# A change to a kernel

A Trainium2 kernel in raw Bass. Each change is traced through the code before it is run; then its result is given, and at the end why.

## The inputs

From the reference program:

~~~python
kernel_name = 'mk_prb_d1_jaxref_r4_4b6281'
~~~

The reference program's inputs, by name, type and shape:

~~~text
L0_attn_hidden_states: float32 [1, 2048, 512]
L0_attn_in_proj_w: float32 [2048, 512]
L0_attn_conv_w: float32 [1024, 4]
L0_attn_conv_b: float32 [1024]
L0_attn_x_proj_w: float32 [64, 1024]
L0_attn_dt_proj_w: float32 [1024, 32]
L0_attn_dt_proj_b: float32 [1024]
L0_attn_A: float32 [1024, 16]
L0_attn_D: float32 [1024]
L0_attn_out_proj_w: float32 [512, 1024]
L0_ffn_gate_w: float32 [64, 512]
L0_ffn_w_gate: float32 [64, 512, 352]
L0_ffn_w_up: float32 [64, 512, 352]
L0_ffn_w_down: float32 [64, 352, 512]
L0_ffn_sw_gate: float32 [512, 704]
L0_ffn_sw_up: float32 [512, 704]
L0_ffn_sw_down: float32 [704, 512]
~~~

## The kernel

This version passes the check below. Parts that the changes do not touch are left out, as marked.

~~~python
from contextlib import ExitStack
import concourse.bass as bass
from concourse import mybir
F32 = mybir.dt.float32
I32 = mybir.dt.int32
U32 = mybir.dt.uint32
F32R = mybir.dt.float32r
ALU = mybir.AluOpType
ACT = mybir.ActivationFunctionType
AX = mybir.AxisListType.X
P = 128
T, H = 2048, 512
KH = H // P
CH = 512
NCH = T // CH
TJ = CH // P
DI, NS, RANK, TAPS = 1024, 16, 32, 4
ND = DI // P
STEPS = NCH * ND
E, TOPK, CAP, I = 64, 6, 64, 352
NP = E // 2
# ... lines 22 to 25 left out
XS = H + E
ROWS = T + CAP
GS = 2
NG = NS // GS
EPS = 1e-5
HD = P // 2
NB = 4
DB = P // NB
NM = NS // NB
JD = 4
# ... lines 36 to 41 left out
def stage1(nc, io, keep):
    with ExitStack() as ctx:
        def sb(name, shape, dt=F32):
            return ctx.enter_context(nc.sbuf_tensor(name, shape, dt))
        def ps(name, shape):
            return ctx.enter_context(nc.psum_tensor(name, shape, F32))
        def sem(name):
            return ctx.enter_context(nc.semaphore(name))
        ssm, ident, gidx, sidx = keep["ssm"], keep["ident"], keep["gidx"], keep["sidx"]
        x, win, tile_in = keep["diag"], keep["C"], keep["tile_in"]
# ... lines 52 to 104 left out
        s_xT, s_xnT = sem("xT_in_psum"), sem("xnT_ready")
# ... lines 106 to 113 left out
        s_zps, s_sz, s_szs = sem("gate_in_psum"), sem("silu_gate_ready"), [sem(f"silu_gate_stored{b}") for b in range(2)]
# ... lines 115 to 125 left out
        xn_v = io["xn_d"][0:T, :].rearrange("(c j p) h -> c p j h", p=P, j=TJ)
        block = ctx.enter_context(nc.Block())
        @block.sync
        def _(sp):
# ... lines 130 to 143 left out
            sp.dma_start(io["xn_d"][T:ROWS, :], zero[0:CAP, :]).then_inc(s_zd, 16)
            def clear_sums(n):
                rows = slice(n * P, (n + 1) * P)
                sp.dma_start(io["moe_a"][rows, :], zero[:, 0:H]).then_inc(s_zd, 16)
                sp.dma_start(io["moe_b"][rows, :], zero[:, 0:H]).then_inc(s_zd, 16)
            def store_gates(c, tiles):
                for d in tiles:
                    sp.wait_ge(s_sz, ND * c + d + 1)
                    sp.dma_start(io["sz_d"][ND * c + d], sz[:, d % 2, :]).then_inc(s_szs[d % 2], 16)
            for c in range(NCH):
# ... lines 154 to 157 left out
                if c == NCH - 1:
                    tile_in.load_gate(sp, 0)
                store_gates(c, range(ND // 2))
                if c == NCH - 1:
                    sp.wait_ge(s_val, NCH)
                    tile_in.load_up(sp, 0)
# ... lines 164 to 168 left out
                sp.dma_start(io["xt_d"][0:STEPS].rearrange("(c d) p t -> c p d t", d=ND)[c], xt[:, :, :]).then_inc(s_xts, 16)
                sp.wait_ge(s_ssm, c + 1)
                for h in range(2):
                    own = slice(c * CH + h * CH // 2, c * CH + (h + 1) * CH // 2)
                    sp.dma_start(io["ts_d"][c][:, h * CH // 2:(h + 1) * CH // 2], ssm[E * h:E * h + RANK, :]).then_inc(s_bcs, 16)
                    sp.dma_start(io["bc_d"][:, own], ssm[E * h + RANK:E * h + E, :]).then_inc(s_bcs, 16)
# ... lines 175 to 178 left out
                    for n in range((NCH - 1) * PER_CHUNK, T // P):
                        clear_sums(n)
                if c == NCH - 2:
                    sp.dma_start(keep["A"][:, :, :], io["A"]).then_inc(keep["s_par"], 16)
# ... lines 183 to 190 stand in the diff
            sp.wait_ge(s_xns, 16 * NCH)
            sp.wait_ge(s_xts, 16 * NCH)
            sp.wait_ge(s_xTs, 16 * NCH)
            sp.wait_ge(s_bcs, 64 * NCH)
        @block.gpsimd
        def _(pool):
            pool.memset(zero[:, :], 0.0).then_inc(s_z, 1)
            pool.memset(ident[:, :], 0.0).then_inc(s_ident, 1)
            pool.memset(mhalf[:, :], -0.5).then_inc(s_const, 1)
            pool.wait_ge(s_ident, 1)
            pool.affine_select(out=ident[:, :], in_=ident[:, :], compare_op=ALU.not_equal, fill=1.0, base=0,
# ... lines 202 to 211 left out
            def w_lo(c, n):
                half, d = order[n]
                tile = d if half == "x" else ND + d
# ... lines 215 to 219 left out
            def first_diagonals(k):
                pool.wait_ge(s_bt, 1)
                pool.wait_ge(s_xn, 2 * TJ)
                pool.tensor_tensor(diag[:, k, :].rearrange("p (a r) -> p a r", a=ND), sel[:, :].unsqueeze(1).to_broadcast([P, ND, HD]),
                                   BT[:, k * ND:k * ND + ND].unsqueeze(2).to_broadcast([P, ND, HD]), ALU.mult).then_inc(keep["s_diag"], 1)
            rstds(0)
            pool.tensor_tensor(sel[:, :], ident[:, 0:P // 2], ident[:, P // 2:P], ALU.add).then_inc(keep["s_sel"], 1)
            pool.wait_ge(keep["s_sel"], 2)
            pool.tensor_tensor(sel4[:, :], sel[:, 0:DB], sel[:, DB:HD], ALU.add).then_inc(keep["s_sel"], 1)
# ... lines 229 to 238 left out
        def _(dve):
# ... lines 240 to 260 left out
            def ln_norm(c):
# ... lines 262 to 264 left out
                for j in range(TJ):
                    dve.tensor_scalar(xs[:, j, 0:H], x[:, c * TJ + j, :],
                                      mv[:, j, 0:1], rstd[:, j:j + 1], ALU.subtract, ALU.mult).then_inc(s_xn, 1)
# ... lines 268 to 281 left out
            def scores(c):
# ... lines 283 to 287 left out
                dve.tensor_tensor(xs[:, :, H:XS], ex[:, :, :], rs[:, :].unsqueeze(2).to_broadcast([P, TJ, E]), ALU.mult).then_inc(s_sc, 1)
# ... lines 289 to 296 left out
            def ranks(c):
# ... lines 298 to 305 left out
                dve.tensor_tensor(val[:, :, :], chosen[:, :, :],
                                  tio[:, c * TJ:c * TJ + TJ].unsqueeze(2).to_broadcast([P, TJ, E]), ALU.mult).then_inc(s_val, 1)
# ... lines 308 to 360 left out
            dve.tensor_copy(lid2[:, 0:CAP], lidx[0:NP, :]).then_inc(s_lid, 1)
            dve.tensor_copy(lid2[:, CAP:2 * CAP], lidx[NP:E, :]).then_inc(s_lid, 1)
            dve.wait_ge(s_lps2, 1)
            dve.tensor_copy(gidx[:, 0:NP], pL_gather).then_inc(s_idx, 1)
            dve.tensor_copy(gidx[:, NP:], pL_gather[:, 0:1]).then_inc(s_idx, 1)
# ... lines 366 to 369 left out
        def _(act):
            act.wait_ge(s_w, 64)
            def w_hi(c, n):
# ... lines 373 to 375 left out
                half, d = order[n]
# ... lines 377 to 379 left out
                act.activation(wp[0][:, n % 2, :], win[:, tile, :], ACT.Copy).then_inc(s_whi, 1)
            def take_xT(c):
                act.wait_ge(s_xT, c + 1)
                if c > 0:
                    act.wait_ge(s_xTs, 16 * c)
                act.activation(xnT[:, :, :], pT[:, :, :], ACT.Copy).then_inc(s_xnT, 1)
                act.activation(xp[0][:, c % 2, :, :], pT[:, :, :], ACT.Copy).then_inc(s_xhi, 1)
            def first_tap(c, d):
# ... lines 388 to 390 left out
                act.activation(xt[:, d, :], pIn[bank["x", d]][:, :], ACT.Identity, bias=cb[:, d:d + 1],
                               scale=cw[:, d, TAPS - 1:TAPS]).then_inc(s_acc, 1)
# ... lines 393 to 395 left out
            def silu_gate(c, d):
# ... lines 397 to 400 left out
                act.activation(sz[:, d % 2, :], pIn[bank["gate", d]][:, :], ACT.Silu).then_inc(s_sz, 1)
            def take_V(c):
# ... lines 403 to 405 left out
                act.activation(V[:, CAP:], pV, ACT.Copy).then_inc(s_V, 1)
            def take_BT(c):
                act.wait_ge(s_btps, c + 1)
                act.activation(BT[:, c * BTC:c * BTC + BTC].rearrange("p (j n) -> p j n", j=JD),
                               pT[:, 0, 0:JD * E].rearrange("p (j e) -> p j e", j=JD)[:, :, RANK:RANK + NS], ACT.Copy).then_inc(s_bt, 1)
# ... lines 411 to 413 left out
            for c in range(NCH):
                act.wait_ge(s_conv, ND * c + ND)
                act.activation(xr[:, :, 0:TAPS - 1], xr[:, :, CH:CH + TAPS - 1], ACT.Copy).then_inc(s_halo, 1)
# ... lines 417 to 421 left out
                act.activation(lT[:, :], pL[:, 0:CH // 2], ACT.Copy).then_inc(s_lT, 1)
# ... lines 423 to 458 left out
                act.activation(ssm[:, :], pL[:, 0:CH // 2], ACT.Copy).then_inc(s_ssm, 1)
            take_BT(NCH - 1)
        @block.tensor
        def _(pe):
            pe.wait_ge(s_ident, 2)
            def turn_x(c):
# ... lines 465 to 472 left out
                ins.then_inc(s_xT, 1)
            def token_halves(c, w, src, kinds, s_each, s_done):
                for k in range(kinds):
                    if s_each is not None:
                        pe.wait_ge(s_each, kinds * c + (k + 1))
                    for h in range(2):
                        ins = pe.matmul(pL[E * h:E * h + E, 0:CH // 2], w[:, k, :], src[:, k, h * CH // 2:(h + 1) * CH // 2],
                                        start=k == 0, stop=k == kinds - 1, skip_group_check=True)
                ins.then_inc(s_done, 1)
            def in_proj(c, n):
                half, d = order[n]
                if 2 * ND * c + n >= 2:
                    was, e = order[n - 2]
                    pe.wait_ge(s_sz if was == "gate" else s_acc, ND * (c if n >= 2 else c - 1) + (e + 1))
                pe.wait_ge(s_wlo, 2 * ND * c + (n + 1))
                parts = [(p, q, k) for p, q in ((1, 0), (0, 1), (0, 0)) for k in range(KH)]
# ... lines 489 to 491 left out
                ins.then_inc(s_in if half == "x" else s_zps, 1)
            def turn_BC(c):
# ... lines 494 to 496 left out
                for j in range(JD):
                    for h in range(2):
                        r = slice(E * h, E * h + E)
                        ins = pe.matmul(pT[r, 0, j * E:j * E + E], ssm[r, j * HD:j * HD + HD], ident[r, r],
                                        start=True, stop=True)
                ins.then_inc(s_btps, 1)
            def turn_logits(c):
# ... lines 504 to 506 left out
                for j in range(TJ):
                    r = slice(E * (j // 2), E * (j // 2) + E)
                    ins = pe.transpose(lg[:, j, :], lT[r, (j % 2) * P:(j % 2 + 1) * P], ident[r, r])
# ... lines 510 to 512 left out
            def turn_ranks(c):
                pe.wait_ge(s_val, c + 1)
                for j in range(TJ):
                    ins = pe.transpose(pV[:, j * P:(j + 1) * P], val[:, j, :], ident[:, :])
# ... lines 517 to 519 left out
            for c in range(NCH):
# ... lines 521 to 525 left out
                token_halves(c, wgate, xnT, KH, None, s_lps)
# ... lines 527 to 540 left out
            pe.wait_ge(s_sz, ND * NCH)
            pe.wait_ge(s_lid, 2)
            pe.transpose(pL_gather, lid2[:, :], ident[0:NP, 0:NP])
            pe.transpose(pL_scatter, lidx[:, :], ident[0:E, 0:E]).then_inc(s_lps2, 1)
def stage2(nc, io, keep):
    with ExitStack() as ctx:
        def sb(name, shape, dt=F32):
            return ctx.enter_context(nc.sbuf_tensor(name, shape, dt))
        def ps(name, shape):
            return ctx.enter_context(nc.psum_tensor(name, shape, F32))
        def sem(name):
            return ctx.enter_context(nc.semaphore(name))
# ... lines 553 to 577 stand in the diff
        hT = sb("expert_h_T", [P, len(IK), P])
        wsc = sb("score_of_slot", [P, STEPS + 2])
        gi = sb("gather_rows", [P, 2], I32)
        pB = ps("p_dBx", [P, 2, GS * CH])
        pY = ps("p_y", [P, CH])
# ... lines 583 to 595 stand in the diff
        s_xTps, s_xT, s_gps, s_ups, s_sg, s_hh, s_hTps, s_hT, s_yps, s_yo = (
            sem("tokensT_in_psum"), sem("tokensT_ready"),
# ... lines 598 to 604 stand in the diff
        def _(sp):
            sp.sem_inc(s_gst, 32)
            sp.sem_inc(s_sz, 16)
            def load_wd(i):
                for m, (at, k) in enumerate(IK):
                    sp.dma_start(wd[0:k, :, m, :], io["w_down"][i][:, at:at + k, :].rearrange("a p h -> p a h")).then_inc(s_wd, 16)
            def spread_dt(n):
                sp.wait_ge(s_dt, n + 1)
                for b in range(NB):
# ... lines 614 to 629 stand in the diff
                else:
                    sp.dma_start(wg[:, :, :, :].rearrange("p a k i -> p (a k i)"), io["sw_gate"]).then_inc(keep["s_w3"], 16)
                sp.wait_ge(s_hc, NG * ND * c + 5)
                if c + 1 < NCH:
                    load_C(sp, c + 1, d)
                elif d < 1:
                    load_xT(sp, d)
                sp.wait_ge(s_dA, NG * i + 1)
                spread_dt(i + 1)
                sp.wait_ge(s_g, i + 1)
                sp.dma_start(sz[:, :], io["sz_d"][i]).then_inc(s_sz, 16)
                sp.dma_start(io["g_d"][i], gb[:, 1 - i % 2, :]).then_inc(s_gst, 16)
                sp.wait_ge(s_ups, i + 2)
                if i + 1 < STEPS:
                    tile_in.load_up(sp, i + 1)
                else:
# ... lines 646 to 652 stand in the diff
                load_wd(i + 1)
            sp.wait_ge(s_g, STEPS + 1)
            sp.dma_start(io["g_d"][STEPS], gb[:, 1, :]).then_inc(s_gst, 16)
            sp.wait_ge(s_dtr, 16 * NB * (NB - 1) * (STEPS + 1))
        @block.gpsimd
        def _(pool):
            pool.memset(yo[:, :, :], 0.0).then_inc(s_yz, 1)
            for t in (hh[:, :], wsc[:, :], sz[:, :], hc[0], hc[1]):
                pool.memset(t, 0.0).then_inc(s_c0, 1)
            pool.iota(si[:, :, :], [[0, 2], [0, 2]], base=T, channel_multiplier=1).then_inc(s_si, 1)
            pool.wait_ge(s_yz, 1)
            for half in range(2):
                own = slice(half * CAP // 2, (half + 1) * CAP // 2)
                pool.dma_start(io["moe_a"][T:ROWS, :][own, :], yo[own, 0, :]).then_inc(s_sa, 16)
                pool.dma_start(io["moe_b"][T:ROWS, :][own, :], yo[own, 0, :]).then_inc(s_sb, 16)
            def gather(n, u):
# ... lines 669 to 676 stand in the diff
                pool.wait_ge(s_sb, 16 * n + 32)
                if not last:
                    for a in range(2):
                        at = n + NP * a
                        col = sidx[:, at:at + 1] if isinstance(n, int) else sidx[:, bass.ds(at, 1)]
                        pool.tensor_copy(si[:, 1 - u, a:a + 1], col).then_inc(s_si, 1)
                pool.wait_ge(s_si, 2 * n + (1 if last else 3))
                pool.sem_inc(s_past, 1)
                for a, (acc, s_s) in enumerate(((io["moe_a"], s_sa), (io["moe_b"], s_sb))):
                    pool.indirect_dma_start(acc, bass.IndirectOffsetOnAxis(ap=si[:, u, a:a + 1].bitcast(U32), axis=0),
                                            yo[CAP * a:CAP * a + CAP, u, :], None, compute_op=ALU.add).then_inc(s_s, 16)
            gather(0, 0)
            with pool.Fori(0, NCH // 2) as cc:
                for cp in range(2):
                    c = 2 * cc + cp
                    with pool.Fori(0, ND // 2) as j:
                        for u in range(2):
                            i = ND * c + (2 * j + u)
                            pool.wait_ge(s_C, 32 * ND * c + 32 * ND)
                            for g in range(NG):
                                m, b, q = g // NB, g % NB, g % NBUF
                                pool.wait_ge(s_sum, 2 * i + (m + 1))
                                pool.wait_ge(s_scan, NG * i + (g + 5))
                                pool.tensor_tensor(hc[m][:, b, :, :], hb[:, q, :, :],
                                                   Cb[:, NM * cp + GS * m:NM * cp + GS * m + GS, :], ALU.mult).then_inc(s_hc, 1)
                                if g == GATHER_AT:
                                    pool.wait_ge(s_xT, i + 1)
# ... lines 704 to 709 left out
        def _(dve):
            dve.sem_inc(s_scan, 4)
            for t in (carry[:, :, :], hb[:, :, :, CH - 1], pY[:, :], pG[:, :]):
                dve.memset(t, 0.0).then_inc(s_c0, 1)
            dve.wait_ge(s_par, 48)
            def next_dt(n):
                dve.wait_ge(s_zl, n + 1)
                dve.tensor_tensor(dts[:, :], pM[:, :], zl[:, :], ALU.add).then_inc(s_dt, 1)
            def next_dtx(n, u):
                dve.wait_ge(s_xa, 16 * n + 16)
# ... lines 720 to 726 stand in the diff
                dve.wait_ge(s_sum, 2 * n + 2)
                dve.tensor_tensor(gb[:, u, :], pY[:, :], sz[:, :], ALU.mult).then_inc(s_g, 1)
            next_dt(0)
            next_dtx(0, 0)
            dve.wait_ge(s_c0, CLEARED)
            dve.sem_inc(s_hc, 4)
            dve.sem_inc(s_hh, 1)
            with dve.Fori(0, NCH) as c:
                with dve.Fori(0, ND // 2) as j:
                    for u in range(2):
                        i = ND * c + (2 * j + u)
                        for g in range(NG):
# ... lines 739 to 745 stand in the diff
                                    hb[:, g % NBUF, s, :], dA[:, g % NBUF, s, :],
                                    pB[:, g % 2, :].rearrange("p (t s) -> p s t", s=GS)[:, s, :],
                                    carry[:, bass.ds(i, 1), n:n + 1].rearrange("p a b -> p (a b)"), ALU.mult, ALU.add)
                            ins.then_inc(s_scan, 1)
# ... lines 750 to 754 left out
                            if g == HH_AT:
                                dve.wait_ge(s_sg, i + 1)
                                dve.wait_ge(s_hTps, i + 1)
                                dve.tensor_tensor(hh[:, :], sg[:, :], pG[:, 0:I], ALU.mult).then_inc(s_hg, 1)
                            if g == HH_AT + 1:
                                dve.wait_ge(s_ups, i + 2)
                                dve.wait_ge(s_hg, i + 1)
                                dve.tensor_tensor(hh[:, :], hh[:, :], pU[:, 0:I], ALU.mult).then_inc(s_hh, 1)
            gate(STEPS, 1)
        @block.scalar
        def _(act):
            act.preload_act_table_set("natural_log_exp_and_others")
            act.wait_ge(s_par, 48)
            def softplus_parts(n, d):
                act.wait_ge(s_dtps, n + 1)
                b = dtb[:, d:d + 1] if isinstance(d, int) else dtb[:, bass.ds(d, 1)]
                act.activation(zl[:, :], pM[:, :], ACT.Abs, bias=b).then_inc(s_za, 1)
                act.wait_ge(s_za, n + 1)
                act.sem_inc(s_past, 1)
                act.activation(pM[:, :], pM[:, :], ACT.Relu, bias=b).then_inc(s_zr, 1)
                act.activation(zl[:, :], zl[:, :], ACT.Exp, scale=-1.0).then_inc(s_ze, 1)
# ... lines 776 to 779 left out
            def dt_blocks(n, u, used):
                act.wait_ge(s_dt, n + 1)
                if used is not None:
                    act.wait_ge(s_dA, used)
                for b in range(NB):
# ... lines 785 to 795 stand in the diff
                act.wait_ge(s_sa, 16 * n + 16)
                act.wait_ge(s_sb, 16 * n + 16)
                act.activation(yo[:, u, :], pG[:, :], ACT.Copy, scale=col).then_inc(s_yo, 1)
            def take_hT(n):
                act.wait_ge(s_hTps, n + 1)
# ... lines 801 to 809 stand in the diff
            def steps(c, cp, j):
                    for u in range(2):
                        i = ND * c + (2 * j + u)
                        d = 2 * j + u
                        act.wait_ge(s_dtc, i + 1)
                        act.wait_ge(s_dtr, 16 * NB * (NB - 1) * i + 16 * NB * (NB - 1))
                        for g in range(NG):
                            q, b = g % NBUF, g % NB
                            row, at = (i + (ND - 1), g + NG - NBUF) if g < NBUF else (i + ND, g - NBUF)
                            act.wait_ge(s_scan, NG * i + (g + 1))
                            act.activation(carry[:, bass.ds(row, 1), GS * at:GS * at + GS].rearrange("p a b -> p (a b)"),
                                           hb[:, q, :, CH - 1], ACT.Copy).then_inc(s_cry, 1)
                            for s in range(GS):
# ... lines 823 to 834 stand in the diff
                                softplus_log(i + 1)
                            if g == SILU_AT:
                                act.wait_ge(s_gps, i + 2)
                                act.activation(sg[:, :], pG[:, 0:I], ACT.Exp, scale=-1.0).then_inc(s_se, 1)
                            if g == SILU_AT + 1:
                                take_hT(i)
                                act.wait_ge(s_se, 2 * i + 1)
                                act.activation(sg[:, :], sg[:, :], ACT.Ln, bias=1.0).then_inc(s_se, 1)
                                act.wait_ge(s_se, 2 * i + 2)
                                act.activation(sg[:, :], sg[:, :], ACT.Exp, scale=-1.0).then_inc(s_sg, 1)
# ... lines 845 to 858 stand in the diff
                        steps(2 * cc + cp, cp, j)
            weight_outputs(STEPS, 0)
            take_hT(STEPS)
            weight_outputs(STEPS + 1, 1)
        @block.tensor
        def _(pe):
# ... lines 865 to 878 stand in the diff
            def dtx_T(n):
                pe.wait_ge(s_dtx, n + 1)
                for j in range(JD):
                    ins = pe.transpose(pM[:, j * P:(j + 1) * P], dtx[:, j * P:(j + 1) * P], ident[:, :])
                ins.then_inc(s_dxTps, 1)
            def gate_or_up(pX, w, ks, s_done):
                for k in ks:
                    for a in range(2):
                        r = slice(CAP * a, CAP * a + CAP)
                        ins = pe.matmul(pX[r, 0:I], xgT[:, k, r], w[:, a, k, :], start=k == 0, stop=k == KH - 1)
                if KH - 1 in ks:
                    ins.then_inc(s_done, 1)
            def transpose_h(n):
                pe.wait_ge(s_hh, n + 1)
                for m, (at, k) in enumerate(IK):
                    ins = pe.transpose(pU[0:k, m * P:(m + 1) * P], hh[:, at:at + k], ident[:, :])
                ins.then_inc(s_hTps, 1)
            def down(n):
                pe.wait_ge(s_hT, n + 1)
                pe.wait_ge(s_wd, 16 * len(IK) * (n + 1))
                for m, (at, k) in enumerate(IK):
                    for a in range(2):
# ... lines 901 to 907 stand in the diff
                out = pB[:, g % 2, :].rearrange("p (i j r s) -> p i j s r", i=2, j=JD, s=GS)
                for j in range(JD):
                    for half in range(2):
# ... lines 911 to 926 stand in the diff
                    for b in range(NB):
# ... lines 928 to 972 stand in the diff
            down(STEPS)
def stage3(nc, io, keep):
    with ExitStack() as ctx:
        def sb(name, shape, dt=F32):
            return ctx.enter_context(nc.sbuf_tensor(name, shape, dt))
        def ps(name, shape):
            return ctx.enter_context(nc.psum_tensor(name, shape, F32))
        def sem(name):
            return ctx.enter_context(nc.semaphore(name))
        xT = keep["C"]
        swg, swu = (w[:, :, :, :].rearrange("p a k i -> p (a k i)").rearrange("p (k i) -> p k i", i=ISH)
                    for w in (keep["tile_in"].wg, keep["tile_in"].wu))
        swd_rows = sb("sw_down_rows", [P, TJ, H])
        swd = [swd_rows[:, m, :] for m in range(TJ)] + [keep["diag"][:, ND + NI + m, :] for m in range(NI - TJ)]
        wo = sb("w_out", [P, ND, H])
        gc = keep["diag"][:, 0:ND, :]
        wp = [sb(f"sw_parts_{n}", [P, 2, 2, KH, P], F32R) for n in ("hi", "lo")]
        xhi, xlo = sb("xT_hi", [P, KH, CH], F32R), sb("xT_lo", [P, KH, CH], F32R)
        xc = keep["C"]
        ma, mb = sb("moe_part_a", [P, TJ, H]), sb("moe_part_b", [P, TJ, H])
# ... lines 993 to 995 left out
        pG = [ps(f"p_shared_g{b}", [P, CH]) for b in range(2)]
        pU = [ps(f"p_shared_u{b}", [P, CH]) for b in range(2)]
        pO = [ps(f"p_out{b}", [P, H]) for b in range(TJ)]
# ... lines 999 to 1014 left out
        block = ctx.enter_context(nc.Block())
        @block.sync
        def _(sp):
# ... lines 1018 to 1025 left out
            for b in range(2):
                sp.sem_inc(s_st[b], 16)
            with sp.Fori(0, NCH) as c:
# ... lines 1029 to 1033 left out
                sp.dma_start(xc[:, bass.ds(TJ * c, TJ), :], x_v[c]).then_inc(s_xc, 16)
# ... lines 1035 to 1042 left out
        def _(pool):
            pool.sem_inc(s_base, 1)
            def residuals(c):
# ... lines 1046 to 1048 left out
                own = slice(TJ * c, TJ * c + TJ) if isinstance(c, int) else bass.ds(TJ * c, TJ)
                pool.tensor_tensor(xc[:, own, :], xc[:, own, :], ma[:, :, :], ALU.add).then_inc(s_base, 1)
            with pool.Fori(0, NCH - 1) as c:
                residuals(c)
                pool.wait_ge(s_xhi, c + 2)
                pool.tensor_tensor(xlo[:, :, :], xT[:, bass.ds(KH * c + KH, KH), :], xhi[:, :, :], ALU.subtract).then_inc(s_xlo, 1)
            residuals(NCH - 1)
        @block.vector
        def _(dve):
            dve.sem_inc(s_res, 1)
            dve.sem_inc(s_hs, 2)
            dve.wait_ge(s_xhi, 1)
            dve.tensor_tensor(xlo[:, :, :], xT[:, 0:KH, :], xhi[:, :, :], ALU.subtract).then_inc(s_xlo, 1)
# ... lines 1062 to 1073 left out
            with dve.Fori(0, NCH) as c:
                for m, n in enumerate(rows):
                    dve.wait_ge(s_sg, NI * c + (m + 1))
                    dve.tensor_tensor(hs[0:n, m, :], sg[0:n, m % 2, :], pU[m % 2][0:n, :], ALU.mult).then_inc(s_hs, 1)
# ... lines 1078 to 1083 left out
                for j in range(TJ):
# ... lines 1085 to 1089 left out
                    dve.tensor_tensor(res[:, j % 2, :], xc[:, bass.ds(TJ * c + j, 1), :].rearrange("p a h -> p (a h)"), pO[j][:, :], ALU.add).then_inc(s_res, 1)
        @block.scalar
        def _(act):
            def x_hi(c):
                own = slice(0, KH) if isinstance(c, int) else bass.ds(KH * c, KH)
                if not isinstance(c, int):
                    act.wait_ge(keep["s_xT3"], 16 * NCH)
                act.activation(xhi[:, :, :], xT[:, own, :], ACT.Copy).then_inc(s_xhi, 1)
# ... lines 1098 to 1100 left out
            def w_hi(m):
                for a, w in enumerate((swg, swu)):
                    act.activation(wp[0][:, m % 2, a, :, 0:rows[m]], w[:, :, m * P:m * P + rows[m]], ACT.Copy).then_inc(s_whi, 1)
            w_hi(0)
            w_hi(1)
            def silus(c):
                for m, n in enumerate(rows):
                    act.wait_ge(s_gu, NI * c + (m + 1))
                    act.wait_ge(s_hs, NI * c + (m + 1))
                    act.activation(sg[0:n, m % 2, :], pG[m % 2][0:n, :], ACT.Silu).then_inc(s_sg, 1)
# ... lines 1111 to 1113 left out
            def k_hi(c, k):
# ... lines 1115 to 1119 left out
                for a, src in enumerate(tiles[k][:2]):
                    act.activation(kp[0][0:tiles[k][2], k % 2, a, :], src, ACT.Copy).then_inc(s_khi, 1)
# ... lines 1122 to 1124 left out
            with act.Fori(0, NCH - 1) as c:
# ... lines 1126 to 1134 left out
        def _(pe):
            pe.sem_inc(s_kused, 2)
            with pe.Fori(0, NCH) as c:
                pe.wait_ge(s_xlo, c + 1)
                pe.sem_inc(s_past, 1)
                for m, n in enumerate(rows):
                    pe.wait_ge(s_wlo, 2 * NI * c + (2 * m + 2))
                    pe.wait_ge(s_hs, NI * c + (m + 1))
                    pe.sem_inc(s_past, 1)
                    for pX, a in ((pG, 0), (pU, 1)):
                        parts = [(w, x, k) for w, x in ((1, xhi), (0, xlo), (0, xhi)) for k in range(KH)]
# ... lines 1146 to 1150 left out
                for k in range(NK):
                    pe.wait_ge(s_klo, 2 * NK * c + (2 * k + 2))
                    pe.sem_inc(s_past, 1)
# ... lines 1154 to 1158 left out
                        if k == NK - 1 and j < TJ - 1:
                            ins.then_inc(s_o, 1)
                    ins.then_inc(s_kused, 1)
class TileInputs:
# ... lines 1163 to 1188 stand in the diff
        sem = lambda name: ctx.enter_context(nc.semaphore(name))
        keep = {
            "ident": sb("identity", [P, P]),
            "sel": sb("half_identity", [P, HD]),
            "sel4": sb("sum_over_states", [P, DB]),
            "BT": sb("B_by_token", [P, (NCH + 1) * BTC]),
            "gidx": sb("gather_lists", [P, NP + 1], I32),
# ... lines 1196 to 1201 left out
            "tile_in": TileInputs(nc, io, ctx),
            "s_sel": sem("sum_weights_set"),
            "s_par": sem("params_loaded"),
            "s_diag": sem("diagonals_ready"),
# ... lines 1206 to 1212 left out
        def load_C(sp, c, a):
            m, own = a // 2, slice(c * CH, c * CH + CH)
            for p in (2 * (a % 2), 2 * (a % 2) + 1):
                row = NS + NM * p + m
                sp.dma_start(keep["C"][p * DB:p * DB + DB, NM * (c % 2) + m, :], io["bc_d"][row:row + 1, own].to_broadcast([DB, CH])).then_inc(keep["s_C"], 16)
        def load_xT(sp, c):
            sp.dma_start(keep["C"][:, KH * c:KH * c + KH, :], io["xnT_d"][c]).then_inc(keep["s_xT3"], 16)
        keep.update(load_C=load_C, load_xT=load_xT)
        with ExitStack() as first:
            keep["ssm"] = first.enter_context(nc.sbuf_tensor("x_proj_out", [2 * E, CH // 2], F32))
            stage1(nc, io, keep)
        keep.update({
            "gated": sb("y_gated", [P, 2, CH]),
            "expert_y": sb("expert_y", [P, 2, H]),
# ... lines 1227 to 1230 left out
def kernel(**inputs):
# ... lines 1232 to 1237 left out
    wdt = np.ascontiguousarray(v["dt_proj_w"].T.reshape(RANK, ND, P).transpose(1, 0, 2))
    col = lambda a: np.ascontiguousarray(a.reshape(ND, P).T)
    dtb = col(v["dt_proj_b"])
    pairs = lambda a: np.stack([a[:NP], a[NP:]], axis=1)
    xpw = v["x_proj_w"]
    by_residue = [xpw[:RANK]] + [xpw[RANK + at + p:RANK + at + NS:NB] for at in (0, NS) for p in range(NB)]
    arrays = {
        "x": v["hidden_states"].reshape(T, H),
        "w_in": tiled(wi.T).reshape(P, KH, 2 * ND, P).transpose(0, 2, 1, 3).reshape(P, 2 * ND, KH * P),
# ... lines 1247 to 1249 left out
        "w_dt": wdt,
        "dt_b": np.concatenate([dtb, dtb[:, :1]], axis=1),
        "A": v["A"].reshape(ND, NB, DB, NM // GS, GS, NB).transpose(5, 2, 0, 3, 1, 4).reshape(P, ND, NS),
        "D": np.concatenate([col(v["D"])] * 2, axis=1),
# ... lines 1254 to 1261 left out
    io = {k: nc.dram_tensor(f"in_{k}", a.shape, F32, kind="ExternalInput").ap() for k, a in arrays.items()}
# ... lines 1263 to 1265 left out
        io[name] = nc.dram_tensor(name, shape, F32, kind="Internal").ap()
# ... lines 1267 to 1270 left out
~~~

## The check

Each version is built for the chip and then run in the instruction-level simulator with its race detector on. The run must end, and the outputs must be finite and agree with the reference within bounds. A version can fail by a data race, a semaphore race, a deadlock, NaN or inf, wrong values, a read of memory that it has not written, or a refusal by the build. The simulator fills memory that was never written with NaN and refuses most reads of bytes that still belong to an earlier tile.

## Change 1, to the kernel above

~~~diff
--- before.py
+++ after.py
@@ -183,8 +183,8 @@
                     sp.dma_start(keep["D"][:, :], io["D"]).then_inc(keep["s_par"], 16)
                     sp.dma_start(keep["dt_b"][:, :], io["dt_b"]).then_inc(keep["s_par"], 16)
                     tile_in.load_dt(sp, 0)
-                    tile_in.load_xa(sp, 0, tile_in.xa)
-                    tile_in.load_dt(sp, 1)
+                    tile_in.load_xa(sp, 0)
+                    tile_in.load_xa(sp, 1)
             for b in range(2):
                 sp.wait_ge(s_szs[b], 16 * STEPS // 2)
             sp.wait_ge(s_zd, 16 * (1 + 2 * T // P))
@@ -553,25 +553,24 @@
         ident, sel, sel4, gidx, sidx = keep["ident"], keep["sel"], keep["sel4"], keep["gidx"], keep["sidx"]
         diag, Cb, A, Dp, dtb = keep["diag"], keep["C"], keep["A"], keep["D"], keep["dt_b"]
         tile_in, BT, load_C, load_xT = keep["tile_in"], keep["BT"], keep["load_C"], keep["load_xT"]
-        wdt, ts = tile_in.wdt, tile_in.ts
+        wdt, ts, xa = tile_in.wdt, tile_in.ts, tile_in.xa
         s_par, s_xa, s_wdt, s_diag, s_C = keep["s_par"], tile_in.s_xa, tile_in.s_wdt, keep["s_diag"], keep["s_C"]
         wg, wu, s_wg, s_wu = tile_in.wg, tile_in.wu, tile_in.s_wg, tile_in.s_wu
         gb, yo, si = (keep[n] for n in ("gated", "expert_y", "scatter_rows"))
         s_gst, s_sa, s_sb = keep["s_gst"], keep["s_sa"], keep["s_sb"]
         wd = sb("w_down_pair", [P, 2, len(IK), H])
         sz = sb("silu_gate_tile", [P, CH])
-        xa = [tile_in.xa, sb("xt_odd_tiles", [P, CH])]
-        Dd = sb("D_diagonal", [P, 2, P])
+        xD = sb("x_times_D", [P, CH])
         zl = sb("dt_ln", [P, CH])
         dts = sb("dt_rows", [P, CH])
         dtr = sb("dt_blocks", [P, 2, NB, CH])
         dtx = sb("dt_x", [P, CH])
-        dtxT = sb("dt_x_T", [P, 2, JD * P])
+        dtxT = sb("dt_x_T", [P, JD * P])
         dA = sb("dA", [P, NBUF, GS, CH])
         hb = sb("state", [P, NBUF, GS, CH])
         hc = [sb("h_times_C", [P, NB, GS, CH])[:, :, :, :], Cb[:, ND:, :].rearrange("p (b s) t -> p b s t", s=GS)]
         carry = sb("state_carry", [P, ND + STEPS, NS])
-        xg = sb("tokens_of_pair", [P, 2, XS])
+        xg = sb("tokens_of_pair", [P, XS])
         xgT = sb("tokens_T", [P, KH, P])
         sg = sb("sigmoid_g", [P, I])
         hh = sb("expert_h", [P, I])
@@ -583,13 +582,13 @@
         pG, pU = ps("p_g", [P, CH]), ps("p_u", [P, CH])
         pM = ps("p_dt", [P, CH])
         s_wd = sem("w_down_loaded")
-        s_xg = [sem(f"tokens_gathered{u}") for u in range(2)]
+        s_xg = sem("tokens_gathered")
         s_yz = sem("zero_rows_set")
         s_gi, s_si = sem("gather_rows_set"), sem("scatter_rows_set")
         s_dtps, s_za, s_zr, s_ze, s_zl, s_dt, s_dtc, s_dtr = (
             sem("dt_in_psum"), sem("dt_abs_ready"), sem("dt_relu_ready"), sem("dt_exp_ready"), sem("dt_ln_ready"),
             sem("dt_ready"), sem("dt_copied"), sem("dt_blocks_loaded"))
-        s_dtx, s_dxTps, s_dxT = sem("dtx_ready"), sem("dtxT_in_psum"), sem("dtxT_ready")
+        s_dtx, s_dxTps, s_dxT = sem("dtx_ready"), sem("dtxT_in_psum"), [sem(f"dtxT_ready{h}") for h in range(2)]
         s_bps, s_dA, s_scan, s_hc, s_sum, s_cry = (sem("dBx_in_psum"), sem("dA_ready"), sem("scan_done"), sem("hc_ready"),
                                                    sem("hc_summed"), sem("carry_saved"))
         s_se, s_hg = sem("sigmoid_parts"), sem("silu_g_ready")
@@ -598,7 +597,7 @@
             sem("expert_g_in_psum"), sem("expert_u_in_psum"), sem("sigmoid_g_ready"), sem("h_ready"), sem("hT_in_psum"), sem("hT_ready"),
             sem("expert_y_in_psum"), sem("expert_y_ready"))
         s_past = sem("wait_passed2")
-        s_sz, s_Dd, s_g, s_c0 = sem("silu_gate_loaded"), sem("D_diagonal_ready"), sem("gated_ready"), sem("buffers_cleared")
+        s_sz, s_xD, s_g, s_c0 = sem("silu_gate_loaded"), sem("x_times_D_ready"), sem("gated_ready"), sem("buffers_cleared")
         CLEARED = 9
         block = ctx.enter_context(nc.Block())
         @block.sync
@@ -614,16 +613,17 @@
                     for p in range(NB):
                         if p != b:
                             sp.dma_start(dtr[DB * p:DB * p + DB, n % 2, b, :], dts[DB * b:DB * b + DB, :]).then_inc(s_dtr, 16)
+            sp.wait_ge(s_dtps, 1)
+            tile_in.load_dt(sp, 1)
             spread_dt(0)
             load_wd(0)
-            tile_in.load_xa(sp, 1, xa[1])
             for i in range(STEPS):
                 c, d = i // ND, i % ND
-                sp.wait_ge(s_dtps, i + 1)
+                sp.wait_ge(s_dtps, i + 2)
                 if i + 2 < STEPS:
                     tile_in.load_dt(sp, i + 2)
                 else:
-                    sp.sem_inc(s_wdt[i % 2], 32)
+                    sp.sem_inc(s_wdt, 32)
                 sp.wait_ge(s_gps, i + 2)
                 if i + 1 < STEPS:
                     tile_in.load_gate(sp, i + 1)
@@ -646,7 +646,7 @@
                     sp.dma_start(wu[:, :, :, :].rearrange("p a k i -> p (a k i)"), io["sw_up"]).then_inc(keep["s_w3"], 16)
                 sp.wait_ge(s_sum, 2 * i + 3)
                 if i + 2 < STEPS:
-                    tile_in.load_xa(sp, i + 2, xa[i % 2])
+                    tile_in.load_xa(sp, i + 2)
                 else:
                     sp.sem_inc(s_xa, 16)
                 sp.wait_ge(s_yps, i + 2)
@@ -669,8 +669,8 @@
                 pool.tensor_copy(gi[:, u:u + 1], gidx[:, n:n + 1] if isinstance(n, int) else gidx[:, bass.ds(n, 1)]).then_inc(s_gi, 1)
                 pool.wait_ge(s_gi, n + 1)
                 pool.sem_inc(s_past, 1)
-                pool.indirect_dma_start(xg[:, u, :], None, io["xn_d"],
-                                        bass.IndirectOffsetOnAxis(ap=gi[:, u:u + 1].bitcast(U32), axis=0)).then_inc(s_xg[u], 16)
+                pool.indirect_dma_start(xg[:, :], None, io["xn_d"],
+                                        bass.IndirectOffsetOnAxis(ap=gi[:, u:u + 1].bitcast(U32), axis=0)).then_inc(s_xg, 16)
             def scatter(n, u, last=False):
                 pool.wait_ge(s_yo, n + 1)
                 pool.wait_ge(s_sa, 16 * n + 32)
@@ -720,7 +720,7 @@
                 dve.wait_ge(s_dt, n + 1)
                 by_row = "p (i j r) -> p i j r"
                 dve.tensor_tensor(dtx[:, :].rearrange("p (j i r) -> p i j r", i=2, j=JD), dts[:, :].rearrange(by_row, i=2, j=JD),
-                                  xa[u][:, :].rearrange(by_row, i=2, j=JD), ALU.mult).then_inc(s_dtx, 1)
+                                  xa[:, u, :].rearrange(by_row, i=2, j=JD), ALU.mult).then_inc(s_dtx, 1)
             def gate(n, u):
                 dve.wait_ge(s_gst, 16 * n + 16)
                 dve.wait_ge(s_sz, 16 * n + 16)
@@ -739,7 +739,7 @@
                             dve.wait_ge(s_hc, NG * i + (g + 1))
                             dve.wait_ge(s_cry, NG * i + (g + 1))
                             dve.wait_ge(s_dA, NG * i + (g + 1))
-                            dve.wait_ge(s_bps, NG * i + (g + 1))
+                            dve.wait_ge(s_bps, NG * i + (g + 2))
                             for s in range(GS):
                                 n = GS * g + s
                                 ins = dve.tensor_tensor_scan(
@@ -785,11 +785,15 @@
                     own = slice(DB * b, DB * b + DB)
                     ins = act.activation(dtr[own, u, b, :], dts[own, :], ACT.Copy)
                 ins.then_inc(s_dtc, 1)
-            def D_diagonal(u, d):
-                act.activation(Dd[:, u, :], ident[:, :], ACT.Copy, scale=d).then_inc(s_Dd, 1)
-            def take_dtxT(n, u):
+            def x_times_D(u, d):
+                act.activation(xD[:, :], xa[:, u, :], ACT.Copy, scale=d).then_inc(s_xD, 1)
+            def take_dtxT(n, part, used):
                 act.wait_ge(s_dxTps, n + 1)
-                act.activation(dtxT[:, u, :], pM[:, :], ACT.Copy).then_inc(s_dxT, 1)
+                if used is not None:
+                    act.wait_ge(s_bps, used)
+                own = slice(part * HD, part * HD + HD)
+                act.activation(dtxT[:, :].rearrange("p (j d) -> p j d", j=JD)[:, :, own],
+                               pM[:, :].rearrange("p (j d) -> p j d", j=JD)[:, :, own], ACT.Copy).then_inc(s_dxT[part], 1)
             def weight_outputs(n, u):
                 col = wsc[:, n:n + 1] if isinstance(n, int) else wsc[:, bass.ds(n, 1)]
                 act.wait_ge(s_yps, n + 1)
@@ -801,9 +805,8 @@
                 act.activation(hT[:, :, :].rearrange("p m s -> p (m s)"), pU[:, 0:len(IK) * P], ACT.Copy).then_inc(s_hT, 1)
             softplus_parts(0, 0)
             softplus_log(0)
-            D_diagonal(0, Dp[:, 0:1])
+            take_dtxT(0, 0, None)
             dt_blocks(0, 0, None)
-            take_dtxT(0, 0)
             act.wait_ge(s_c0, CLEARED)
             act.wait_ge(s_sa, 32)
             act.wait_ge(s_sb, 32)
@@ -823,12 +826,18 @@
                                 ins = act.activation(dA[:, q, s, :], dtr[:, u, b, :], ACT.Exp,
                                                      scale=A[:, bass.ds(d, 1), GS * g + s:GS * g + s + 1].rearrange("p a b -> p (a b)"))
                             ins.then_inc(s_dA, 1)
+                            if g == 0:
+                                act.wait_ge(s_sum, 2 * i + 1)
+                                act.wait_ge(s_xa, 16 * i + 16)
+                                x_times_D(u, Dp[:, bass.ds(d, 1)])
+                            if g == 1:
+                                take_dtxT(i, 1, NG * i + 1)
                             if g == WEIGHT_AT:
                                 weight_outputs(i, u)
                                 act.wait_ge(s_xTps, i + 1)
                                 for a in range(2):
                                     r = slice(CAP * a, CAP * a + CAP)
-                                    act.activation(wsc[r, bass.ds(i + 2, 1)], xg[r, u, bass.ds(i + (H + NP * a), 1)], ACT.Copy)
+                                    act.activation(wsc[r, bass.ds(i + 2, 1)], xg[r, bass.ds(i + (H + NP * a), 1)], ACT.Copy)
                                 act.activation(xgT[:, :, :].rearrange("p k s -> p (k s)"), pU[:, :], ACT.Copy).then_inc(s_xT, 1)
                             if g == SOFTPLUS_AT:
                                 softplus_parts(i + 1, d + 1)
@@ -845,14 +854,12 @@
                             if g == DT_COPY_AT:
                                 dt_blocks(i + 1, 1 - u, NG * i + 1)
                             if g == NG - 1:
-                                take_dtxT(i + 1, 1 - u)
+                                take_dtxT(i + 1, 0, NG * i + 7)
                                 for a in range(ND):
                                     ins = act.activation(
                                         diag[:, bass.ds(d + ND * (1 - cp), 1), a * HD:a * HD + HD].rearrange("p x r -> p (x r)"), sel[:, :],
                                         ACT.Copy, scale=BT[:, bass.ds(BTC * c + (BTC + ND * d + a), 1)])
                                 ins.then_inc(s_diag, 1)
-                                act.wait_ge(s_sum, 2 * i + 1)
-                                D_diagonal(1 - u, Dp[:, bass.ds(d + 1, 1)])
             with act.Fori(0, NCH // 2) as cc:
                 for cp in range(2):
                     with act.Fori(0, ND // 2) as j:
@@ -865,14 +872,14 @@
             for s_free in (s_gps, s_ups, s_yps):
                 pe.sem_inc(s_free, 1)
             pe.sem_inc(s_sum, 1)
+            pe.sem_inc(s_bps, 1)
             pe.wait_ge(keep["s_sel"], 3)
-            def dt_proj(n, u, half):
-                pe.wait_ge(s_wdt[u], 32 * half)
-                r = slice(RANK * u, RANK * u + RANK)
-                pe.matmul(pM[:, :], wdt[r, :], ts[r, :], start=True, stop=True).then_inc(s_dtps, 1)
-            def tokens_T(n, u, half):
-                pe.wait_ge(s_xg[u], 16 * half)
-                xgk = xg[:, u, 0:H].rearrange("s (p k) -> s k p", k=KH)
+            def dt_proj(n):
+                pe.wait_ge(s_wdt, 32 * n + 32)
+                pe.matmul(pM[:, :], wdt[:, :], ts[:, :], start=True, stop=True).then_inc(s_dtps, 1)
+            def tokens_T(n):
+                pe.wait_ge(s_xg, 16 * n + 16)
+                xgk = xg[:, 0:H].rearrange("s (p k) -> s k p", k=KH)
                 for k in range(KH):
                     ins = pe.transpose(pU[:, k * P:(k + 1) * P], xgk[:, k, :], ident[:, :])
                 ins.then_inc(s_xTps, 1)
@@ -901,7 +908,7 @@
                         r = slice(CAP * a, CAP * a + CAP)
                         ins = pe.matmul(pG[r, :], hT[0:k, m, r], wd[0:k, a, m, :], start=m == 0, stop=m == len(IK) - 1)
                 ins.then_inc(s_yps, 1)
-            def dBx(i, cp, u, g):
+            def dBx(i, cp, g):
                 pe.wait_ge(s_scan, NG * i + (g + 3))
                 pe.sem_inc(s_past, 1)
                 m, b = g // NB, g % NB
@@ -911,16 +918,16 @@
                         k = slice(HD * half, HD * half + HD)
                         for p in range(NB):
                             at = (p % 2 * NM + GS * m) * HD
-                            ins = pe.matmul(out[DB * p:DB * p + DB, half, j, :, :], dtxT[k, u, j * P + DB * b:j * P + DB * b + DB],
+                            ins = pe.matmul(out[DB * p:DB * p + DB, half, j, :, :], dtxT[k, j * P + DB * b:j * P + DB * b + DB],
                                             diag[k, ND * cp + 2 * j + p // 2, at:at + GS * HD].rearrange("k (s r) -> k s r", s=GS),
                                             start=True, stop=True)
                 ins.then_inc(s_bps, 1)
-            def skip(i, u):
+            def skip(i):
                 pe.wait_ge(s_g, i + 1)
-                pe.wait_ge(s_Dd, i + 1)
+                pe.wait_ge(s_xD, i + 1)
                 for b in range(NB):
                     own = slice(DB * b, DB * b + DB)
-                    pe.matmul(pY[own, :], Dd[:, u, own], xa[u][:, :], start=True, stop=False, skip_group_check=True)
+                    pe.matmul(pY[own, :], ident[:, own], xD[:, :], start=True, stop=False, skip_group_check=True)
             def sum_states(i, m, steps_ago):
                 pe.wait_ge(s_hc, NG * i + (NB * m + 8 - NG * steps_ago))
                 for s in range(GS):
@@ -928,45 +935,44 @@
                         ins = pe.matmul(pY[DB * b:DB * b + DB, :], sel4[:, :], hc[m][:, b, s, :],
                                         start=False, stop=m == 1 and s == GS - 1, skip_group_check=True)
                 ins.then_inc(s_sum, 1)
-            dt_proj(0, 0, 1)
+            dt_proj(0)
             dtx_T(0)
-            tokens_T(0, 0, 1)
+            tokens_T(0)
             pe.wait_ge(s_c0, CLEARED)
             with pe.Fori(0, NCH // 2) as cc:
                 for cp in range(2):
                     c = 2 * cc + cp
-                    with pe.Fori(0, ND // 2) as j:
-                        for u in range(2):
-                            i = ND * c + (2 * j + u)
-                            half = ND // 2 * c + (j + 1)
-                            pe.wait_ge(s_diag, ND * c + ND)
-                            pe.wait_ge(s_dxT, i + 1)
-                            dBx(i, cp, u, 0)
-                            dt_proj(i + 1, 1 - u, half + u)
-                            dBx(i, cp, u, 1)
-                            pe.wait_ge(s_xT, i + 1)
-                            pe.wait_ge(s_yo, i + 1)
-                            pe.wait_ge(s_wg, 16 * i + 16)
-                            gate_or_up(pG, wg, range(KH), s_gps)
-                            dBx(i, cp, u, 2)
-                            sum_states(i, 1, 1)
-                            transpose_h(i)
-                            dBx(i, cp, u, 3)
-                            pe.wait_ge(s_hT, i + 1)
-                            pe.wait_ge(s_wu, 16 * i + 16)
-                            gate_or_up(pU, wu, range(KH // 2), s_ups)
-                            dBx(i, cp, u, 4)
-                            gate_or_up(pU, wu, range(KH // 2, KH), s_ups)
-                            dBx(i, cp, u, 5)
-                            dtx_T(i + 1)
-                            dBx(i, cp, u, 6)
-                            skip(i, u)
-                            sum_states(i, 0, 0)
-                            dBx(i, cp, u, 7)
-                            pe.wait_ge(s_hg, i + 1)
-                            down(i)
-                            pe.wait_ge(s_hh, i + 2)
-                            tokens_T(i + 1, 1 - u, half + u)
+                    with pe.Fori(0, ND) as d:
+                        i = ND * c + d
+                        pe.wait_ge(s_diag, ND * c + ND)
+                        pe.wait_ge(s_dxT[0], i + 1)
+                        dBx(i, cp, 0)
+                        pe.wait_ge(s_dxT[1], i + 1)
+                        dt_proj(i + 1)
+                        dBx(i, cp, 1)
+                        pe.wait_ge(s_xT, i + 1)
+                        pe.wait_ge(s_yo, i + 1)
+                        pe.wait_ge(s_wg, 16 * i + 16)
+                        gate_or_up(pG, wg, range(KH), s_gps)
+                        dBx(i, cp, 2)
+                        sum_states(i, 1, 1)
+                        transpose_h(i)
+                        dBx(i, cp, 3)
+                        pe.wait_ge(s_hT, i + 1)
+                        pe.wait_ge(s_wu, 16 * i + 16)
+                        gate_or_up(pU, wu, range(KH // 2), s_ups)
+                        dBx(i, cp, 4)
+                        gate_or_up(pU, wu, range(KH // 2, KH), s_ups)
+                        dBx(i, cp, 5)
+                        dtx_T(i + 1)
+                        dBx(i, cp, 6)
+                        skip(i)
+                        sum_states(i, 0, 0)
+                        dBx(i, cp, 7)
+                        pe.wait_ge(s_hg, i + 1)
+                        down(i)
+                        pe.wait_ge(s_hh, i + 2)
+                        tokens_T(i + 1)
             sum_states(STEPS, 1, 1)
             transpose_h(STEPS)
             pe.wait_ge(s_yo, STEPS + 1)
@@ -1163,26 +1169,24 @@
     def __init__(self, nc, io, ctx):
         sb = lambda name, shape: ctx.enter_context(nc.sbuf_tensor(name, shape, F32))
         self.io = io
-        self.wdt = sb("w_dt", [2 * RANK, P])
-        self.ts = sb("ts_tile", [2 * RANK, CH])
-        self.xa = sb("xt_for_dtx", [P, CH])
+        self.wdt = sb("w_dt", [RANK, P])
+        self.ts = sb("ts_tile", [RANK, CH])
+        self.xa = sb("xt_for_dtx", [P, 2, CH])
         self.wg = sb("w_gate_pair", [P, 2, KH, I])
         self.wu = sb("w_up_pair", [P, 2, KH, I])
         self.s_wg = ctx.enter_context(nc.semaphore("w_gate_loaded"))
         self.s_wu = ctx.enter_context(nc.semaphore("w_up_loaded"))
         self.s_xa = ctx.enter_context(nc.semaphore("xt_for_dtx_loaded"))
-        self.s_wdt = [ctx.enter_context(nc.semaphore(f"dt_operands_loaded{u}")) for u in range(2)]
-    def load_xa(self, sp, i, xa):
-        sp.dma_start(xa[:, :], self.io["xt_d"][i]).then_inc(self.s_xa, 16)
+        self.s_wdt = ctx.enter_context(nc.semaphore("dt_operands_loaded"))
+    def load_xa(self, sp, i):
+        sp.dma_start(self.xa[:, i % 2, :], self.io["xt_d"][i]).then_inc(self.s_xa, 16)
     def load_gate(self, sp, i):
         sp.dma_start(self.wg[:, :, :, :], self.io["w_gate"].rearrange("n a (p k) i -> n p a k i", k=KH)[i]).then_inc(self.s_wg, 16)
     def load_up(self, sp, i):
         sp.dma_start(self.wu[:, :, :, :], self.io["w_up"].rearrange("n a (p k) i -> n p a k i", k=KH)[i]).then_inc(self.s_wu, 16)
     def load_dt(self, sp, i):
-        u = i % 2
-        r = slice(RANK * u, RANK * u + RANK)
-        sp.dma_start(self.wdt[r, :], self.io["w_dt"][i % ND]).then_inc(self.s_wdt[u], 16)
-        sp.dma_start(self.ts[r, :], self.io["ts_d"][i // ND]).then_inc(self.s_wdt[u], 16)
+        sp.dma_start(self.wdt[:, :], self.io["w_dt"][i % ND]).then_inc(self.s_wdt, 16)
+        sp.dma_start(self.ts[:, :], self.io["ts_d"][i // ND]).then_inc(self.s_wdt, 16)
 def layer_kernel(nc, io):
     with ExitStack() as ctx:
         sb = lambda name, shape, dt=F32: ctx.enter_context(nc.sbuf_tensor(name, shape, dt))
~~~

### Trace

1. Inventory.
- Stage 1 tail: `load_xa(sp, 1)` replaces `load_dt(sp, 1)`.
- Stage 2 buffers: `xa` becomes [P,2,CH] in `TileInputs`; `Dd` goes and `xD` comes; `dtxT` and `xg` become single.
- Semaphores: `s_xg` and `s_wdt` become single; `s_dxT` becomes a pair by column half; `s_Dd` becomes `s_xD`.
- SP: a `s_dtps` wait and `load_dt(1)` precede `spread_dt(0)`, and the loop waits for `i + 2`.
- Pool: the gather writes `xg[:, :]`.
- DVE: reads `xa[:, u, :]` and waits `s_bps` one higher.
- ACT: `x_times_D` at g 0; `take_dtxT` splits into part 1 at g 1 and part 0 at g 7.
- PE: `s_bps` gets one count in advance, `skip` uses `ident` and `xD`, and the loop is `Fori(0, ND)`.
- `TileInputs`: `wdt` and `ts` have 32 partitions.

2. `s_wdt` counts. `dt_proj(n)` waits `32 * n + 32`. `load_dt(0)` gives 32. SP then waits `s_dtps` 1 and issues `load_dt(1)`, giving 64. Trip 0 waits `s_dtps` 2, met by `dt_proj(1)`, then issues `load_dt(2)`. Trip 15 waits 17 and loads 17, so `dt_proj(17)` sees 576. With STEPS = 32, trip 30 waits 32 and adds 32, reaching 1056, which `dt_proj(32)` needs. Every overwrite of `wdt` and `ts` follows the completed matmul that read them, and each pair of loads starts after the former pair was waited in full. Neither bytes nor counts can mix.

3. Does SP's later wait close a cycle? `dt_proj(i + 1)` now needs `dBx(i,0)` and ACT's g 1 of step i. That ACT step needs the `s_dtr` from `spread_dt(i)`, issued in SP trip i-1 or before the loop, and `load_xa(i)`, issued in trip i-2 or in stage 1. PE's end of trip i-1 needs `load_wd(i-1)`, also earlier. No prerequisite lies in SP trip i after its first wait.

4. `s_bps` offset. `pe.sem_inc(s_bps, 1)` precedes every dBx; after `dBx(i,g)` the value is 1 + 8i + g + 1. DVE's `NG * i + (g + 2)` matches: 2 at (0,0), 9 at (0,7), 257 at (31,7). PE is the only visible incrementer.

5. Can the single `dtxT` be overwritten while PE reads it? dBx uses b = g % 4 at columns `j * P + DB * b`. Part 0 (columns 0..63 of each j) serves g 0, 1, 4, 5; part 1 serves g 2, 3, 6, 7. `take_dtxT(i + 1, 0, NG * i + 7)` waits for `dBx(i,5)`, whose value is exactly 8i+7. `take_dtxT(i, 1, NG * i + 1)` waits for `dBx(i-1,7)`, value 8i+1; at i = 0 the advance count meets it. Forward, `dBx(i,0)` follows `s_dxT[0]` >= i+1, and `s_dxT[1]` >= i+1 is waited before g 1. Both directions are covered.

6. `pM` must now keep the transpose until ACT's g 1. Its next writer is `dt_proj(i + 1)`, placed after `pe.wait_ge(s_dxT[1], i + 1)`. That also prevents ACT reading and PE writing one bank together. `dtx` itself is rewritten only after `s_dt` i+2, which depends on `dt_proj(i+1)`, behind `dtx_T(i)`.

7. ACT at g 1 of step i waits for `dBx(i-1,7)`: can that depend on ACT later than g 1? It needs scan (i-1,5), whose dA and carry save came in ACT step i-1. It also needs `skip(i-1)`, with `s_xD` from (i-1,0) and `s_g` from DVE's step i-1, and hc products from Pool. None reaches forward. `softplus_parts(i + 1)` needs `dt_proj(i + 1)`, so `SOFTPLUS_AT` must be at least 1; at 1 the code order still puts the take first. Its definition is left out, so the value 0 stays an unseen risk.

8. `xD`. `skip` computes `ident[:, own]`^T times `xD`, giving xD rows `own` in `pY[own]`, equal to D times x. K is 128, M is 32 and N is 512, one bank, start flag per quadrant as before. ACT overwrites after `s_sum` 2i+1, which with its advance count means `sum_states(i-1,0)`, issued after `skip(i-1)`; matmuls complete in order. PE reads after `s_xD` i+1. The scale `Dp[:, bass.ds(d, 1)]` is [P,1] and within 2·ND columns.

9. `xa`. Slot u equals i % 2 because ND is even. `load_xa(i + 2)` waits `s_sum` 2i+3, meaning `sum_states(i,0)`, behind `skip(i)` and therefore behind ACT's read of slot u. DVE's read of step i is earlier still. The final counts also hold: 32 loads plus the step-30 increment reach 528, needed by `next_dtx(32)`.

10. Two early `load_xa` transfers share `s_xa`, and DVE waits 16. The skill's DMA page warns that partial completions of two such transfers can mix. In the earlier code load 1 stood in stage 2, behind the stage boundary and the wait for `s_dt` >= 1. `s_gst` has the same shape: `gate(n)` waits for store n-2 while n-1 may be out, and that passes. In steady state `load_xa(i+2)` follows `dtx_T(i+1)`, which proves load i+1 landed. The new pair is issued closer together, but in one queue, and ahead of the stage boundary and the whole dt chain. It is a residual hazard for a strict detector, not a certain report.

11. Does load 1 in stage 1 read written DRAM? `xt_d[1]` belongs to the same chunk-0 store as `xt_d[0]`, which `load_xa(0)` already reads here. Whatever orders one orders the other.

12. `xg` single. PE reads it in `tokens_T(i)`; ACT copies the wsc columns from it after `s_xTps`, then the `xgT` activation increments `s_xT`. Pool waits `s_xT, i + 1` at `GATHER_AT`; the gather call itself is in left-out lines following that wait. ACT is FIFO, so the earlier column reads are behind that increment. `s_xg` counts one gather in flight: 16, 32, up to 528 for `tokens_T(32)`. The highest column is 31 + 512 + 32 = 575, inside XS = 576.

13. Startup order. ACT's `take_dtxT(0, 0, None)` waits for `dtx_T(0)`, which needs DVE's `next_dt(0)` and `next_dtx(0, 0)`; these need ACT's softplus, already issued. `spread_dt(0)` needs only `s_dt`. ACT's loop then finds `s_dtr` from SP. Startup advances.

14. Diagonal writes. At d = 0 ACT rewrites the other chunk parity after `s_bps` 8i+7, so the former chunk's dBx is finished. The removed `s_sum` wait guarded only `Dd`; its replacement stands at g 0.

15. Space. Stage 2 loses 2048 (odd xa), 1024, 2048 and 2304 bytes, and gains 2048 for `xD` and 2048 in `xa`: net minus 3328. Stages 1 and 3 grow by 2048 through the persistent `xa`; their totals cannot be formed from the printed lines.

16. Weighing. The single `dtxT` is the riskiest new access, closed by `take_dtxT(i + 1, 0, NG * i + 7)` and `take_dtxT(i, 1, NG * i + 1)`. No certain fault appears. Remaining doubts, in order, are the two early loads on `s_xa`, stage-1 or stage-3 space, and the hidden `SOFTPLUS_AT`. The forecast is that it passes.

Verdict before the run: it passes the check (chance of passing: 83 in 100).

### Result

The version passed the check.

## Why change 1 passed

A near version deadlocked:

~~~text
DeadlockException: Deadlock detected!
simulate(): machine quiescent with 10 timeline(s) still parked — deadlock:
  The program has branches, so an instruction said to be still to come may never run.
  Core 0: PE is stuck at I-6829 (Matmult, kernel.py:877): dt_operands_loaded (Sem103) is 1024 and must be >= 1056. Everything found on this core that adds to it has run; SP I-3600 (DMACopy, kernel.py:1187) is the last in program order.
  Core 0: PL is stuck at I-4071 (TensorTensor, kernel.py:698): scan_done (Sem181) is 253 and must be >= 254. DVE I-4210 (TensorScalarPtr, kernel.py:743) adds 1 on each pass of its loop, and DVE is stuck in that loop at I-8366; 15 more instructions would add to it.
[cut]
~~~

From that version to this one:

~~~diff
--- before.py
+++ after.py
@@ -623,4 +623,6 @@
                 if i + 2 < STEPS:
                     tile_in.load_dt(sp, i + 2)
+                else:
+                    sp.sem_inc(s_wdt, 32)
                 sp.wait_ge(s_gps, i + 2)
                 if i + 1 < STEPS:
~~~

The place most easily broken is the end of the single `s_wdt` count. PE's last trip, i = 31, still calls `dt_proj(i + 1)`, so it waits for 32 · 32 + 32 = 1056. Real loads exist only for 0 to 31, and 32 pairs of 16 + 16 give 1024. The missing 32 comes from `sp.sem_inc(s_wdt, 32)`, run first in trip 30 after `sp.wait_ge(s_dtps, i + 2)` passes at 32.

The near version lacks that `else` branch. Its message reports PE at `dt_operands_loaded` 1024, needing 1056, with everything that adds to it already run. Since `dBx(i, cp, 1)` stands after `dt_proj(i + 1)`, the scan of step 31, g = 1 gets no input. `s_scan` stays at 4 + 248 + 1 = 253, while Pool waits for 8 · 31 + 6 = 254. The Pool line is thus a consequence.

The rule comes from the code and the message: a wait needs enough increments that can still run.

The single `dtxT` is kept right by `take_dtxT(i + 1, 0, NG * i + 7)`, which follows `dBx(i,5)`, and `take_dtxT(i, 1, NG * i + 1)`, which follows `dBx(i-1,7)`. Versions without those waits were not run.

The trace in hindsight. The forecast was right. Step 2 decided the matter shown by the near version: it carried `s_wdt` to trip 30 and found 1056, which `dt_proj(32)` needs. Steps 4 to 6 closed the reuse of `dtxT` and `pM`. Step 7 left `SOFTPLUS_AT` open, its value being unprinted; the pass rules out 0, which would have locked ACT against `dt_proj(i + 1)`. Step 15's doubt about space in the other stages is settled by the build. Step 10's doubt about two early loads on `s_xa` is settled for this checker. Step 12 rested partly on the left-out gather call, and step 11 on the left-out wait before `load_xa(sp, 0)`.

To carry over. When per-parity semaphores are merged into one running count and the consumer runs one step past the last real load, compute the final wait and total every increment that can reach it, the stand-in `sem_inc` included.
